# Reordered start-up of the raw-Bass cross-network kernel: staging loads moved to the sync queue, bias-sum and bias-weight products swapped on TensorE, first batch's transposes moved ahead

A Trainium2 kernel in raw Bass, reviewed for correctness before it was run.

## The reference

~~~python
import numpy as np
import jax
import jax.numpy as jnp
def _softmax(x, axis=-1):
    return jax.nn.softmax(x, axis=axis)
def _gelu(x):
    return jax.nn.gelu(x, approximate=True)
def _silu(x):
    return jax.nn.silu(x)
def _sigmoid(x):
    return jax.nn.sigmoid(x)
def _layernorm(x, axis=-1, eps=1e-5):
    m = jnp.mean(x, axis=axis, keepdims=True)
    v = jnp.var(x, axis=axis, keepdims=True)
    return (x - m) / jnp.sqrt(v + eps)
def _scatter_add(tgt, idx, src, axis=0):
    return tgt.at[idx].add(src)
def _segment_sum(src, seg, n):
    return jax.ops.segment_sum(src, seg, n)
kernel_name = 'mk_rec_standalone_d1_rec_5a872a'
def setup_inputs(seed: int = 0):
    np.random.seed(seed)
    _w = jnp.asarray
    def _rec_inputs():
        import jax
        import jax.numpy as jnp
        _rk = jax.random.key(seed)
        r_inputs = -7.10856e-05 + 0.999911 * jax.random.normal(jax.random.fold_in(_rk, 1), (16384, 4096), jnp.float32)
        return r_inputs
    r_inputs = _rec_inputs()
    def _L0_rec_setup():
        import jax, jax.numpy as jnp
        import numpy as np
        B, D, L = (16384, 4096, 6)
        key = jax.random.key(seed)
        k_x, k_w = jax.random.split(key)
        inputs = jax.random.normal(k_x, (B, D), dtype=jnp.float32)
        bound = float(np.sqrt(6.0 / (D + 1)))
        w = jax.random.uniform(k_w, (L, D, 1), dtype=jnp.float32, minval=-bound, maxval=bound)
        b = jnp.zeros((L, D), dtype=jnp.float32)
        return {'inputs': inputs, 'w': w, 'b': b}
    _L0_rec_all = _L0_rec_setup()
    _L0_rec_in = {k: v for k, v in _L0_rec_all.items() if k in ('w', 'b', )}
    del _L0_rec_all
    return {
        "r_inputs": r_inputs,
        "L0_rec_w": _L0_rec_in["w"],
        "L0_rec_b": _L0_rec_in["b"],
    }
def reference(r_inputs, L0_rec_w, L0_rec_b):
    import jax
    import jax.numpy as jnp
    def _L0_rec_ref(inputs, w, b):
        import jax, jax.numpy as jnp
        import numpy as np
        B, D, L = (16384, 4096, 6)
        x0 = inputs
        def step(x, wb):
            wi, bi = wb
            xw = jnp.matmul(x, wi)
            x_new = x0 * xw + bi + x
            return (x_new, None)
        x, _ = jax.lax.scan(step, inputs, (w, b))
        return x
    y = _L0_rec_ref(r_inputs, L0_rec_w, L0_rec_b)
    return y
_drawn_inputs = setup_inputs
def setup_inputs(seed=0):
    import zlib
    import numpy as np
    out = dict(_drawn_inputs(seed))
    spreads = {'L0_rec_b': (0.0, 0.1)}
    factors = {}
    for name, (base, spread) in spreads.items():
        noise = np.random.default_rng([zlib.crc32(name.encode()), seed]).standard_normal(out[name].shape)
        drawn = base * np.exp(spread * noise) if base else spread * noise
        out[name] = jnp.asarray(drawn.astype(out[name].dtype))
    for name, factor in factors.items():
        out[name] = (out[name] * factor).astype(out[name].dtype)
    return out
~~~

## The kernel before

This version passed the check below.

~~~python
from contextlib import ExitStack
import concourse.bass as bass
from concourse import mybir
F32 = mybir.dt.float32
ALU = mybir.AluOpType
ACT = mybir.ActivationFunctionType
P = 128
Q = 32
G = P // Q
TB = 2
BR = 4
KM = 2
NCHUNK = 4
LP = 8
BANK = 512
HALF_BANKS = 4
def cross_network(nc, x, w, b, out):
    rows, D = x.shape
    L = w.shape[0]
    n_tiles = rows // P
    n_batches = n_tiles // TB
    n_slots = BR * TB
    n_rounds = n_batches // BR
    CH = D // NCHUNK
    KB = CH // Q
    HALF = HALF_BANKS * BANK
    n_halves = D // HALF
    assert L <= LP and G * LP == Q and n_tiles % n_slots == 0 and D % HALF == 0 and CH % (Q * G) == 0
    w_rows = w.rearrange("l d a -> l (d a)")
    with ExitStack() as ctx:
        def sb(name, shape):
            return ctx.enter_context(nc.sbuf_tensor(name, shape, F32))
        def ps(name, shape):
            return ctx.enter_context(nc.psum_tensor(name, shape, F32))
        def sem(name):
            return ctx.enter_context(nc.semaphore(name))
        tiles = sb("tiles", [P, n_slots, D])
        blocks = sb("blocks", [P, NCHUNK, TB, CH])
        weights = sb("weights", [P, D // Q, Q])
        c_last = sb("c_last", [P, D])
        ones = sb("ones", [P, P])
        earlier = sb("earlier", [L, LP])
        ident = sb("ident", [L, LP])
        group_mask = sb("group_mask", [P, G])
        lanes = sb("lanes", [P, P // LP])
        layer_sel = sb("layer_sel", [P, KM, LP])
        cw_part = sb("cw_part", [L, n_halves])
        cw_sum = sb("cw_sum", [L, 1])
        cw_diag = sb("cw_diag", [L, LP])
        cw = sb("cw", [P, LP])
        spread = sb("spread", [P, TB, KM, G, Q])
        growth = sb("growth", [P, TB, LP])
        scale = sb("scale", [P, 2, TB, LP])
        w_stage = tiles[:, n_slots - 1, :]
        b_stage = tiles[0:L, n_slots - 2, :]
        cw_prod = tiles[0:L, n_slots - 3, :]
        dots = ps("dots", [P, TB, KM, Q])
        turned = ps("turned", [P, TB, LP])
        scratch = ps("scratch", [P, HALF])
        x_landed = [sem(f"x_landed{s}") for s in range(n_slots)]
        y_stored = [sem(f"y_stored{s}") for s in range(n_slots)]
        w_landed = [sem(f"w_landed{g}") for g in range(G)]
        b_landed = sem("b_landed")
        stage_zeroed = sem("stage_zeroed")
        ones_ready = sem("ones_ready")
        zeros_ready = sem("zeros_ready")
        masks_built = sem("masks_built")
        weights_ready = sem("weights_ready")
        group_mask_ready = sem("group_mask_ready")
        scratch_filled = sem("scratch_filled")
        products_summed = sem("products_summed")
        cw_summed = sem("cw_summed")
        cw_diag_ready = sem("cw_diag_ready")
        scratch_copied = sem("scratch_copied")
        blocks_ready = sem("blocks_ready")
        blocks_used = sem("blocks_used")
        dots_spread = sem("dots_spread")
        turned_ready = sem("turned_ready")
        growth_ready = sem("growth_ready")
        scale_ready = sem("scale_ready")
        tiles_done = sem("tiles_done")
        block = ctx.enter_context(nc.Block())
        @block.sync
        def _(sp):
            for s in range(n_slots):
                if s == n_slots - 3:
                    sp.wait_ge(products_summed, n_halves)
                    sp.wait_ge(scratch_filled, 2 * n_halves)
                    sp.wait_ge(weights_ready, 1)
                sp.dma_start(tiles[:, s, :], x[s * P:(s + 1) * P, :]).then_inc(x_landed[s], 16)
            with sp.Fori(1, n_rounds) as r:
                for s in range(n_slots):
                    sp.wait_ge(y_stored[s], r * 16)
                    sp.dma_start(tiles[:, s, :], x[bass.ds((r * n_slots + s) * P, P), :]).then_inc(x_landed[s], 16)
        @block.gpsimd
        def _(pool):
            nc.gpsimd.memset(w_stage[:, 0:D // 2], 0.0).then_inc(stage_zeroed, 1)
            nc.gpsimd.memset(layer_sel[:], 0.0).then_inc(zeros_ready, 1)
            nc.gpsimd.memset(ident[:], 0.0).then_inc(zeros_ready, 1)
            pool.wait_ge(ones_ready, 1)
            nc.gpsimd.affine_select(out=earlier[:], in_=ones[0:L, 0:LP], compare_op=ALU.is_ge, fill=0.0,
                                    base=-1, pattern=[[1, LP]], channel_multiplier=-1).then_inc(masks_built, 1)
            pool.wait_ge(zeros_ready, 2)
            nc.gpsimd.affine_select(out=ident[:], in_=ident[:], compare_op=ALU.not_equal, fill=1.0,
                                    base=0, pattern=[[-1, LP]], channel_multiplier=1).then_inc(masks_built, 1)
            for q in range(P // LP):
                m = q // G % KM
                nc.gpsimd.affine_select(out=layer_sel[:, m, :], in_=layer_sel[:, m, :],
                                        compare_op=ALU.not_equal, fill=1.0,
                                        base=-q * LP, pattern=[[-1, LP]],
                                        channel_multiplier=1).then_inc(masks_built, 1)
                pool.wait_ge(masks_built, 3 + q)
            nc.gpsimd.affine_select(out=lanes[:], in_=ones[:, 0:P // LP], compare_op=ALU.is_ge, fill=0.0,
                                    base=0, pattern=[[-LP, P // LP]],
                                    channel_multiplier=1).then_inc(masks_built, 1)
            pool.wait_ge(masks_built, 3 + P // LP)
            nc.gpsimd.affine_select(out=lanes[:], in_=lanes[:], compare_op=ALU.is_ge, fill=0.0,
                                    base=LP - 1, pattern=[[LP, P // LP]],
                                    channel_multiplier=-1).then_inc(masks_built, 1)
        @block.scalar
        def _(act):
            act.dma_start(b_stage, b).then_inc(b_landed, 16)
            act.wait_ge(stage_zeroed, 2)
            for g in range(G):
                at = g * Q + g * LP
                act.dma_start(w_stage[at:at + L, :], w_rows).then_inc(w_landed[g], 16)
            for h in range(n_halves):
                act.wait_ge(scratch_filled, n_halves + h + 1)
                nc.scalar.copy(c_last[:, h * HALF:(h + 1) * HALF], scratch[:]).then_inc(scratch_copied, 1)
            act.wait_ge(scratch_filled, 2 * n_halves + 1)
            nc.scalar.copy(cw[:], scratch[:, 0:LP]).then_inc(scratch_copied, 1)
            def make_growth(batch, first=False):
                act.wait_ge(blocks_used, (batch + 1) * NCHUNK)
                if first:
                    act.wait_ge(group_mask_ready, 1)
                for g in range(G):
                    nc.scalar.activation(spread[:, :, :, g, :], dots[:], ACT.Copy,
                                         scale=group_mask[:, g:g + 1]).then_inc(dots_spread, 1)
                act.wait_ge(turned_ready, batch + 1)
                if not first:
                    act.wait_ge(scale_ready, batch * TB)
                nc.scalar.activation(growth[:], turned[:], ACT.Identity,
                                     bias=ones[:, 0:1]).then_inc(growth_ready, 1)
            def store(batch, round_, q):
                for t in range(TB):
                    s = q * TB + t
                    act.wait_ge(tiles_done, batch * TB + t + 1)
                    act.dma_start(out[bass.ds((round_ * n_slots + s) * P, P), :],
                                  tiles[:, s, :]).then_inc(y_stored[s], 16)
            make_growth(0, first=True)
            for q in range(1, BR):
                store(q - 1, 0, q - 1)
                make_growth(q)
            with act.Fori(1, n_rounds) as r:
                store(r * BR - 1, r - 1, BR - 1)
                make_growth(r * BR)
                for q in range(1, BR):
                    store(r * BR + q - 1, r, q - 1)
                    make_growth(r * BR + q)
            store(n_batches - 1, n_rounds - 1, BR - 1)
            for s in range(n_slots):
                act.wait_ge(y_stored[s], 16 * n_rounds)
        @block.vector
        def _(dve):
            nc.vector.memset(w_stage[:, D // 2:D], 0.0).then_inc(stage_zeroed, 1)
            nc.vector.memset(ones[:], 1.0).then_inc(ones_ready, 1)
            for g in range(G):
                dve.wait_ge(w_landed[g], 16)
            dve.wait_ge(stage_zeroed, 2)
            nc.vector.transpose(weights[:].rearrange("p k q -> p (k q)"), w_stage).then_inc(weights_ready, 1)
            for h in range(n_halves):
                dve.wait_ge(scratch_filled, h + 1)
                at = slice(h * HALF, (h + 1) * HALF)
                nc.vector.tensor_tensor_reduce(out=cw_prod[:, at], in0=scratch[0:L, :], in1=w_stage[0:L, at],
                                               scale=1.0, scalar=0.0, op0=ALU.mult, op1=ALU.add,
                                               accum_out=cw_part[:, h:h + 1]).then_inc(products_summed, 1)
            dve.wait_ge(products_summed, n_halves)
            nc.vector.reduce_sum(cw_sum[:], cw_part[:], mybir.AxisListType.X).then_inc(cw_summed, 1)
            dve.wait_ge(cw_summed, 1)
            dve.wait_ge(masks_built, 4 + P // LP)
            nc.vector.tensor_scalar(cw_diag[:], ident[:], cw_sum[:, 0:1], None, ALU.mult).then_inc(cw_diag_ready, 1)
            nc.vector.reduce_sum(group_mask[:], lanes[:].rearrange("p (i g) -> p g i", g=G),
                                 mybir.AxisListType.X).then_inc(group_mask_ready, 1)
            def transpose_chunk(batch, q, c):
                nc.vector.transpose(blocks[:, c, :, :].rearrange("p t n -> p (t n)"),
                                    tiles[:, q * TB:(q + 1) * TB, c * CH:(c + 1) * CH]
                                    ).then_inc(blocks_ready, 1)
            def scan(batch, q):
                dve.wait_ge(growth_ready, batch + 1)
                for t in range(TB):
                    nc.vector.tensor_tensor_scan(scale[:, q % 2, t, 0:L], growth[:, t, 0:L], cw[:, 0:L],
                                                 1.0, ALU.mult, ALU.add).then_inc(scale_ready, 1)
            def finish(batch, q, t):
                s = q * TB + t
                dve.wait_ge(scale_ready, batch * TB + t + 1)
                nc.vector.scalar_tensor_tensor(out=tiles[:, s, :], in0=tiles[:, s, :],
                                               scalar=scale[:, q % 2, t, L - 1:L], in1=c_last[:],
                                               op0=ALU.mult, op1=ALU.add).then_inc(tiles_done, 1)
            def transpose_and_finish(batch, q, landed):
                for s in range(q * TB, (q + 1) * TB):
                    dve.wait_ge(x_landed[s], landed)
                for c in range(NCHUNK):
                    dve.wait_ge(blocks_used, (batch - 1) * NCHUNK + c + 1)
                    transpose_chunk(batch, q, c)
                    if c == 1:
                        scan(batch - 1, (q - 1) % BR)
                    if c % 2 == 1:
                        finish(batch - 1, (q - 1) % BR, c // 2)
            for t in range(TB):
                dve.wait_ge(x_landed[t], 16)
                for c in range(NCHUNK):
                    last = nc.vector.transpose(blocks[:, c, t, :], tiles[:, t, c * CH:(c + 1) * CH])
                    if t == TB - 1:
                        last.then_inc(blocks_ready, 1)
            dve.wait_ge(scratch_copied, n_halves + 1)
            for q in range(1, BR):
                transpose_and_finish(q, q, 16)
            with dve.Fori(1, n_rounds) as r:
                for q in range(BR):
                    transpose_and_finish(r * BR + q, q, r * 16 + 16)
            scan(n_batches - 1, BR - 1)
            for t in range(TB):
                finish(n_batches - 1, BR - 1, t)
        @block.tensor
        def _(pe):
            pe.wait_ge(b_landed, 16)
            pe.wait_ge(ones_ready, 1)
            pe.wait_ge(masks_built, 2)
            for h in range(2 * n_halves):
                if h >= 1 and h <= n_halves:
                    pe.wait_ge(products_summed, h)
                if h > n_halves:
                    pe.wait_ge(scratch_copied, h - n_halves)
                for c in range(HALF_BANKS):
                    at = (h % n_halves) * HALF + c * BANK
                    into = scratch[:, c * BANK:(c + 1) * BANK]
                    if h < n_halves:
                        last = nc.tensor.matmul(into[0:L, :], earlier[:, 0:L], b_stage[:, at:at + BANK],
                                                start=True, stop=True)
                    else:
                        last = nc.tensor.matmul(into, ones[0:L, :], b_stage[:, at:at + BANK],
                                                start=True, stop=True)
                last.then_inc(scratch_filled, 1)
            pe.wait_ge(scratch_copied, n_halves)
            pe.wait_ge(cw_diag_ready, 1)
            nc.tensor.matmul(scratch[:, 0:LP], ones[0:L, :], cw_diag[:], start=True,
                             stop=True).then_inc(scratch_filled, 1)
            pe.wait_ge(weights_ready, 1)
            parts = G // KM
            def batch_dots(batch, first=False):
                if not first:
                    pe.wait_ge(dots_spread, batch * G)
                for c in range(NCHUNK):
                    pe.wait_ge(blocks_ready, batch * NCHUNK + c + 1)
                    for k in range(0, KB, KM):
                        i = k // KM % parts
                        at = i * KM * Q
                        last = nc.tensor.matmul(dots[at:at + KM * Q, :, :, :],
                                                weights[:, c * KB + k:c * KB + k + KM, :],
                                                blocks[:, c, :, k * Q:(k + KM) * Q],
                                                start=(c == 0 and k < parts * KM),
                                                stop=(c == NCHUNK - 1 and k >= KB - parts * KM),
                                                tile_position=(0, at))
                    last.then_inc(blocks_used, 1)
                pe.wait_ge(dots_spread, batch * G + G)
                if not first:
                    pe.wait_ge(growth_ready, batch)
                else:
                    pe.wait_ge(masks_built, 4 + P // LP)
                for t in range(TB):
                    for m in range(KM):
                        last = nc.tensor.matmul(turned[:, t, :], spread[:, t, m, :, :], layer_sel[:, m, :],
                                                start=(m == 0), stop=(m == KM - 1))
                last.then_inc(turned_ready, 1)
            batch_dots(0, first=True)
            with pe.Fori(1, n_batches) as n:
                batch_dots(n)
_INS = ["r_inputs", "L0_rec_w", "L0_rec_b"]
def kernel(**inputs):
    import numpy as _np
    import concourse.bacc as _bacc
    from concourse import mybir as _mybir
    from concourse.bass_utils import run_bass_kernel_spmd as _run
    nc = _bacc.Bacc("TRN2", target_bir_lowering=False, num_devices=1)
    arrays, args = {}, []
    for name in _INS:
        a = _np.ascontiguousarray(inputs[name])
        arrays[f"in_{name}_dram"] = a
        args.append(nc.dram_tensor(f"in_{name}_dram", a.shape, _mybir.dt.from_np(a.dtype), kind="ExternalInput").ap())
    shape = tuple(arrays["in_r_inputs_dram"].shape)
    out = nc.dram_tensor("out_0_dram", shape, _mybir.dt.float32, kind="ExternalOutput").ap()
    cross_network(nc, *args, out)
    r = _run(nc, [arrays], core_ids=[0])
    return r.results[0]["out_0_dram"]
~~~

## The change

The change shortens the prologue. The sync queue now loads the biases, the first x tile and the weights, so the scalar queue starts with compute. TensorE forms the broadcast bias sum first, and ScalarE copies it to `c_last` while VectorE transposes the weights and the first batch. The bias-weight products follow in the same `scratch` banks, and the steady-state loops stay as they were.

~~~diff
--- before.py
+++ after.py
@@ -81,12 +81,17 @@
         tiles_done = sem("tiles_done")
         block = ctx.enter_context(nc.Block())
         @block.sync
         def _(sp):
-            for s in range(n_slots):
+            sp.dma_start(b_stage, b).then_inc(b_landed, 16)
+            sp.dma_start(tiles[:, 0, :], x[0:P, :]).then_inc(x_landed[0], 16)
+            sp.wait_ge(stage_zeroed, 2)
+            for g in range(G):
+                at = g * Q + g * LP
+                sp.dma_start(w_stage[at:at + L, :], w_rows).then_inc(w_landed[g], 16)
+            for s in range(1, n_slots):
                 if s == n_slots - 3:
                     sp.wait_ge(products_summed, n_halves)
-                    sp.wait_ge(scratch_filled, 2 * n_halves)
                     sp.wait_ge(weights_ready, 1)
                 sp.dma_start(tiles[:, s, :], x[s * P:(s + 1) * P, :]).then_inc(x_landed[s], 16)
             with sp.Fori(1, n_rounds) as r:
                 for s in range(n_slots):
@@ -118,15 +123,10 @@
                                     base=LP - 1, pattern=[[LP, P // LP]],
                                     channel_multiplier=-1).then_inc(masks_built, 1)
         @block.scalar
         def _(act):
-            act.dma_start(b_stage, b).then_inc(b_landed, 16)
-            act.wait_ge(stage_zeroed, 2)
-            for g in range(G):
-                at = g * Q + g * LP
-                act.dma_start(w_stage[at:at + L, :], w_rows).then_inc(w_landed[g], 16)
             for h in range(n_halves):
-                act.wait_ge(scratch_filled, n_halves + h + 1)
+                act.wait_ge(scratch_filled, h + 1)
                 nc.scalar.copy(c_last[:, h * HALF:(h + 1) * HALF], scratch[:]).then_inc(scratch_copied, 1)
             act.wait_ge(scratch_filled, 2 * n_halves + 1)
             nc.scalar.copy(cw[:], scratch[:, 0:LP]).then_inc(scratch_copied, 1)
             def make_growth(batch, first=False):
@@ -167,10 +167,16 @@
             for g in range(G):
                 dve.wait_ge(w_landed[g], 16)
             dve.wait_ge(stage_zeroed, 2)
             nc.vector.transpose(weights[:].rearrange("p k q -> p (k q)"), w_stage).then_inc(weights_ready, 1)
+            for t in range(TB):
+                dve.wait_ge(x_landed[t], 16)
+                for c in range(NCHUNK):
+                    last = nc.vector.transpose(blocks[:, c, t, :], tiles[:, t, c * CH:(c + 1) * CH])
+                    if t == TB - 1:
+                        last.then_inc(blocks_ready, 1)
             for h in range(n_halves):
-                dve.wait_ge(scratch_filled, h + 1)
+                dve.wait_ge(scratch_filled, n_halves + h + 1)
                 at = slice(h * HALF, (h + 1) * HALF)
                 nc.vector.tensor_tensor_reduce(out=cw_prod[:, at], in0=scratch[0:L, :], in1=w_stage[0:L, at],
                                                scale=1.0, scalar=0.0, op0=ALU.mult, op1=ALU.add,
                                                accum_out=cw_part[:, h:h + 1]).then_inc(products_summed, 1)
@@ -205,14 +211,8 @@
                     if c == 1:
                         scan(batch - 1, (q - 1) % BR)
                     if c % 2 == 1:
                         finish(batch - 1, (q - 1) % BR, c // 2)
-            for t in range(TB):
-                dve.wait_ge(x_landed[t], 16)
-                for c in range(NCHUNK):
-                    last = nc.vector.transpose(blocks[:, c, t, :], tiles[:, t, c * CH:(c + 1) * CH])
-                    if t == TB - 1:
-                        last.then_inc(blocks_ready, 1)
             dve.wait_ge(scratch_copied, n_halves + 1)
             for q in range(1, BR):
                 transpose_and_finish(q, q, 16)
             with dve.Fori(1, n_rounds) as r:
@@ -226,23 +226,22 @@
             pe.wait_ge(b_landed, 16)
             pe.wait_ge(ones_ready, 1)
             pe.wait_ge(masks_built, 2)
             for h in range(2 * n_halves):
-                if h >= 1 and h <= n_halves:
-                    pe.wait_ge(products_summed, h)
+                if 1 <= h <= n_halves:
+                    pe.wait_ge(scratch_copied, h)
                 if h > n_halves:
-                    pe.wait_ge(scratch_copied, h - n_halves)
+                    pe.wait_ge(products_summed, h - n_halves)
                 for c in range(HALF_BANKS):
                     at = (h % n_halves) * HALF + c * BANK
                     into = scratch[:, c * BANK:(c + 1) * BANK]
-                    if h < n_halves:
+                    if h >= n_halves:
                         last = nc.tensor.matmul(into[0:L, :], earlier[:, 0:L], b_stage[:, at:at + BANK],
                                                 start=True, stop=True)
                     else:
                         last = nc.tensor.matmul(into, ones[0:L, :], b_stage[:, at:at + BANK],
                                                 start=True, stop=True)
                 last.then_inc(scratch_filled, 1)
-            pe.wait_ge(scratch_copied, n_halves)
             pe.wait_ge(cw_diag_ready, 1)
             nc.tensor.matmul(scratch[:, 0:LP], ones[0:L, :], cw_diag[:], start=True,
                              stop=True).then_inc(scratch_filled, 1)
             pe.wait_ge(weights_ready, 1)
~~~

## The check

The check is the build for the chip, then a run in the instruction-level simulator with its race detector on. The run must end, and the outputs must be finite and agree with the reference within bounds. The ways it can end:

A. it passes
B. a data race: two accesses to the same memory (SBUF, PSUM or DRAM) that nothing orders, a PSUM bank conflict among them
C. a semaphore race: a wait that different increments can meet, or an increment or clear that is not ordered with a wait and can change what the wait sees
D. deadlock or hang: instructions wait on each other for ever, whether the build finds the cycle, the simulator stops, or the run times out
E. NaN or inf turns up in an output or on the way
F. wrong values: finite, but they differ from the reference by more than the check allows
G. a read of memory that was never written or still holds another tile's data, or an access out of bounds
H. the build refuses the kernel: no space, an operand or instruction that the hardware rules do not allow, or a check of the builder such as low-precision accumulation
I. the chip stops the program with an error

## The review, before the run

Numbers used: D=4096, L=6, `n_slots`=8, `n_halves`=2, `n_batches`=64, `n_rounds`=16. `w_stage` is slot 7, `b_stage` is slot 6 and `cw_prod` is slot 5.

**`scratch` (four PSUM banks), the riskiest buffer.** TensorE writes it five times.
- h=0 and h=1 are the `ones` matmuls over 128 partitions, giving `scratch_filled` 1 and 2.
- ScalarE copies each on `act.wait_ge(scratch_filled, h + 1)`. TensorE enters h=1 and h=2 only after `pe.wait_ge(scratch_copied, h)`, that is 1 and 2.
- h=2 and h=3 are the `earlier` matmuls into partitions 0:6, giving 3 and 4. VectorE waits for `n_halves + h + 1`, which is 3 and 4. TensorE enters h=3 after `products_summed` reaches 1.
- The `cw_diag` matmul is the fifth. The dropped `pe.wait_ge(scratch_copied, n_halves)` is already met at h=2. The last VectorE read is covered because `cw_diag_ready` follows `dve.wait_ge(products_summed, n_halves)`.
- ScalarE's final copy waits for 5, after VectorE has finished with the banks.

No two engines can be in a `scratch` bank together. The PSUM page of the Trainium skill says that even two reads by different engines collide there; the ScalarE and VectorE reads are separated by these waits.

**Dropped `sp.wait_ge(scratch_filled, 2 * n_halves)`, the place deserving least trust.** Slot 6 is reloaded at s=6 while matmuls read `b_stage`. The matmuls now finish with the product passes. VectorE's second product waits for `scratch_filled` 4, then raises `products_summed` to 2, which SP awaits at s=5. All sixteen `b_stage` matmuls therefore precede the reload through a transitive chain. Under the old order the `ones` pass came last, so the direct wait was needed; now it is redundant.

**Slots 5 and 7.** `cw_prod` is written only by the two products, both before `products_summed` 2. `w_stage` is read by the weight transpose (`weights_ready` 1) and by the products. SP waits for both before s=5.

**Weight staging.** Both zero halves raise `stage_zeroed` to 2 before SP issues the four weight DMAs. Each has its own `w_landed[g]`, and VectorE waits for all four at 16 before the transpose and products. The DMA page of the Trainium skill says queue order alone does not order DMA writes; every overlapping reuse here goes through a completion wait.

**First batch.** The block transposes wait for `x_landed[0]` and `x_landed[1]`. Both DMAs are issued before SP's s=5 wait, so no cycle arises through `products_summed`. `blocks_ready` still reaches 4, and the t=0 writes still precede the incrementing t=1 writes on VectorE. Batch 1 overwrites a chunk only after `blocks_used` passes c+1. `finish` writes tile 0 only after growth and scale for batch 0, hence after TensorE consumed those chunks.

**Deadlock walk.** SP needs only the two memsets to reach s=1..4. TensorE h=0 needs `b_landed`, `ones_ready` and two masks. ScalarE's first instruction waits only for h=0. VectorE then needs w, x0, x1 and `scratch_filled` 3, which depends on two ScalarE copies. The chain is acyclic. `masks_built` still ends at 2+16+2=20, matching `4 + P // LP`.

**Consumers.** `c_last` and `cw` are guarded by `dve.wait_ge(scratch_copied, n_halves + 1)` before any `scan` or `finish`. `group_mask` keeps its semaphore.

**Loops.** Increment counts per trip for `x_landed`, `y_stored`, `dots_spread`, `growth_ready` and `tiles_done` are unchanged.

**Values and initialisation.** `(h % n_halves) * HALF` gives the same bias columns for either order, and the branch test was inverted with it. ScalarE reads all 128 partitions only after the `ones` passes wrote them. VectorE reads only 0:6 after the `earlier` passes. The arithmetic is unchanged.

**Build.** Shapes, tile positions and allocations are unchanged. The moved DMAs are plain float32 copies, valid from SP.

Chances: A 93%, B 3%, C 1%, D 1%, E 0.3%, F 0.7%, G 0.5%, H 0.4%, I 0.1%.

Forecast: A

## The result

The version passed the check.

## Which parts matter

Each of these was run through the same check:

- the change without its part at lines 85 to 88 (from `for s in range(n_slots):`) of the kernel before: deadlocked ("DeadlockException: Deadlock detected! / simulate(): machine quiescent with 8 timeline(s) still parked — deadlock: /   core 0 I-233: parked on SemWait { wait: SyncWait { sync_type: semaphore, id: 127, ant_name: Some("scratch_filled"), wait_mode: sem_ge_imm, wait_value: Some(1), wait_reg: None }, receive_overhead_ns: 8 }")
- the change without its part at lines 122 to 128 (from `act.dma_start(b_stage, b).then_inc(b_landed, 16)`) of the kernel before: failed with a data race ("RaceCondition: Single-core race (core 0) / WRITE(tiles) without proper synchronization with prior op WRITE(tiles) that updates b_landed to 16, but this WRITE only waited on b_landed >= 0. Both are SDMA packets (numbered per (queue, engine) ring, over the whole run, in the order their producers registered them): prior is packets on HWDGE queue of SP (qSPDynamicHW) engines 0,1,2,3,4,5 (#0 on engine 0); current is packets on HWDGE queue of Activation (qActDynamicHW) engines 0,1,2,3,4,5 (#0 on engine 0): different DMA queues, and nothing but a waited semapho")
- the change without its part at lines 171 to 172 (from `for h in range(n_halves):`) of the kernel before: failed with a data race ("PsumBankConflict: PSUM bank conflict (core 0): Activation READ(scratch) and the earlier DVE READ(scratch) both use PSUM bank 2, partitions 0-31, and nothing orders them: the earlier instruction is DVE instruction #4 and engine Activation is only synchronized with DVE instructions through #2. Two engines may not access one 2048-byte PSUM bank within the same 32-partition quadrant at the same time, reads included and whether or not their bytes overlap (here partitions 0-5 on DVE and 0-127 on Activation): the bank is one single-ported RAM per partition and ")

## Why

The start-up now shares `scratch` in a new order, and three engines had to be renumbered together for it.

**`scratch`.**
- TensorE's passes h=0 and h=1 are the `ones` matmuls and raise `scratch_filled` to 1 and 2. ScalarE copies on `act.wait_ge(scratch_filled, h + 1)`.
- TensorE enters h=1 and h=2 only past `pe.wait_ge(scratch_copied, h)`. Passes h=2 and h=3 raise the count to 3 and 4.
- VectorE reads on `dve.wait_ge(scratch_filled, n_halves + h + 1)`. TensorE enters h=3 past `pe.wait_ge(products_summed, h - n_halves)`.
- The `cw_diag` matmul sits behind `cw_diag_ready`, which follows `dve.wait_ge(products_summed, n_halves)`. It raises the count to 5, which ScalarE's last copy awaits.

The run without the part at lines 171 to 172 shows how narrow this is. VectorE then keeps `h + 1`, the same counts ScalarE uses, and the simulator stops with a PsumBankConflict between an Activation READ and an earlier DVE READ of `scratch`. Those thresholds would also have let the products be taken on the broadcast sums instead of the `earlier` sums; the run stopped before any value was compared.

If TensorE had kept its old waits, it would stop before h=1 on `products_summed` 1. VectorE would stop before its first product on `scratch_filled` 3, which TensorE raises only at h=2. Each would wait for the other (not run).

**The staging loads.** Each of them must be issued by exactly one queue.
- Without the part at lines 85 to 88, no queue issues them. ScalarE's first wait, for `scratch_filled` 1, comes before everything else it does. The increment comes after TensorE's `pe.wait_ge(b_landed, 16)`, whose DMA no longer exists. The message shows a timeline parked on exactly `scratch_filled` with value 1. This is a missing increment, not a cycle.
- Without the part at lines 122 to 128, both queues issue them. The simulator reports two unordered WRITEs to `tiles`, one from the SP queue and one from the Activation queue, the earlier of them feeding `b_landed`.

**The reload of slot 6.** `sp.wait_ge(scratch_filled, 2 * n_halves)` was dropped, although TensorE reads `b_stage` from that slot. All sixteen matmuls on `b_stage` finish before `scratch_filled` reaches 4. VectorE's second product waits for 4 and then raises `products_summed` to 2, and SP awaits 2 at s=5, before it reloads slots 5, 6 and 7. The passing run, with the race detector on, accepts this chain. Under the old order the `ones` passes came after the products, so dropping the wait there would have let the reload meet their reads (not run).

**The first batch.** Its transposes wait for `x_landed[0]` and `x_landed[1]`. Tile 0 is issued right after the biases, and tile 1 needs only the two memsets behind `stage_zeroed`. Both come before SP's wait at s=5, so VectorE cannot block the loads it needs.

**Not settled.** No run restores the dropped waits one at a time, and none leaves out only the TensorE swap. The parts at lines 122 to 128 and 171 to 172 each hold a second edit: ScalarE's new threshold, and the early transposes. Neither is tested alone; without the part at lines 171 to 172 the first batch is not transposed at all, since its later transposes stay deleted. No run measures whether the prologue became shorter.

## On a chip

The pass leaves open how the new overlap behaves on a chip, and whether it saves time; no device run or timing is shown. The PSUM page of the Trainium skill says overlapping accesses to one bank and quadrant by two engines raise an error there, so the `scratch` waits matter just as much; that they cover this prologue rests on the code and the simulator's detectors.

## The review in hindsight

The forecast was right. The deciding step was counting `scratch_filled` from 1 to 5 and pairing each value with one reader: "ScalarE copies each on `act.wait_ge(scratch_filled, h + 1)`" against VectorE at "3 and 4". The run without the part at lines 171 to 172 puts VectorE back on ScalarE's counts and fails with the read-against-read bank conflict that the review said these waits prevent.

Its second strong step was to close the dropped wait by a chain rather than by the author's deletion: `scratch_filled` 4, then `products_summed` 2, then SP at s=5. No left-out run isolates that wait, but the race detector accepted the whole version.

The deadlock walk covered the staging loads by stating what SP needs to issue them. The run without the part at lines 85 to 88 shows that the run cannot end without that issue. No real flaw in the reasoning appears.

## What to carry to other kernels

When passes that share a PSUM buffer are swapped, write down the counter value after each pass and match every reader's threshold to it. Here one reader left on the old numbers gave a bank conflict between two reads. When a load moves to another queue, check that exactly one queue issues it: with none the waiters park for ever, and with two that nothing orders the writes race. Before a wait is dropped, name the chain of waits that now implies it.
